# A change to a kernel

A Trainium2 kernel in raw Bass. Each change is traced through the code before it is run; then its result is given, and at the end why.

## The inputs

The reference program's inputs, by name, type and shape:

~~~text
L0_attn_a_x: float32 [2, 1024, 128]
L0_attn_a_Wq: float32 [128, 128]
L0_attn_a_Wk: float32 [128, 128]
L0_attn_a_Wv: float32 [128, 128]
L0_attn_a_Wo: float32 [128, 128]
L0_attn_b_fwd_a_logit: float32 [128]
L0_attn_b_fwd_Wx: float32 [128, 128]
L0_attn_b_fwd_bx: float32 [128]
L0_attn_b_fwd_Wgx: float32 [128, 128]
L0_attn_b_fwd_bgx: float32 [128]
L0_attn_b_fwd_Wga: float32 [128, 128]
L0_attn_b_fwd_bga: float32 [128]
L0_attn_b_fwd_Wo: float32 [128, 128]
L0_attn_b_fwd_bo: float32 [128]
L0_attn_b_bwd_a_logit: float32 [128]
L0_attn_b_bwd_Wx: float32 [128, 128]
L0_attn_b_bwd_bx: float32 [128]
L0_attn_b_bwd_Wgx: float32 [128, 128]
L0_attn_b_bwd_bgx: float32 [128]
L0_attn_b_bwd_Wga: float32 [128, 128]
L0_attn_b_bwd_bga: float32 [128]
L0_attn_b_bwd_Wo: float32 [128, 128]
L0_attn_b_bwd_bo: float32 [128]
L0_attn_b_ld_W: float32 [128, 128]
L0_attn_b_ld_b: float32 [128]
L0_ffn_weight: float32 [128, 128]
L0_ffn_alpha: float32 [1]
L0_ffn_bias: float32 [128]
L1_attn_a_Wq: float32 [128, 128]
L1_attn_a_Wk: float32 [128, 128]
L1_attn_a_Wv: float32 [128, 128]
L1_attn_a_Wo: float32 [128, 128]
L1_attn_a_bo: float32 [128]
L1_attn_b_W_query: float32 [16, 128, 8]
L1_attn_b_W_key: float32 [16, 128, 8]
L1_attn_b_W_val: float32 [16, 128, 8]
L1_attn_b_W_out: float32 [16, 8, 128]
L1_ffn_Wg: float32 [128, 8]
L1_ffn_We: float32 [128, 128]
L1_ffn_be: float32 [128]
~~~

## The kernel

This version passes the check below. Parts that the changes do not touch are left out, as marked.

~~~python
from contextlib import ExitStack
import numpy as np
import concourse.bass as bass
from concourse import mybir
ALU = mybir.AluOpType
ACT = mybir.ActivationFunctionType
AX = mybir.AxisListType
F32 = mybir.dt.float32
BF16 = mybir.dt.bfloat16
F16 = mybir.dt.float16
P = 128
B, S = 2, 1024
N = B * S
NC = N // 512
NT = N // P
H, D = 16, 8
SCALE = float(D) ** -0.5
LN_EPS = 1e-5
DEN_EPS = 1e-8
HALF = 16
QT = P - 1 - 2 * HALF
WT = -(-S // QT)
QW = WT * QT
KW = WT * P
# ... lines 25 to 30 left out
PAIRS = H // 2
KR = 48
ROW_PARTS = ((2, 1, 0, 1, 0, 0), (0, 1, 2, 0, 1, 0))
GROUPS = 4
# ... lines 35 to 38 left out
AHEAD_W = 5
WG = ((0, 4), (4, 4), (8, 3))
OW = 3 * QT
# ... lines 42 to 47 left out
def build(nc, xT, weights, biases, wg, out, stages=8):
    with ExitStack() as ctx:
        def sb(name, shape, dt=F32):
# ... lines 51 to 61 stand in the diff
        wide = ctx.enter_context(nc.psum_tensor("wide", [P, 6, 512], F32))
        def bk(i):
            return wide[:, i, :] if i < 6 else bank[i - 6][:, :]
        x = sb("x", [P, N])
        xcsq = sb("xcsq", [P, 2 * N])
        xc, sq = xcsq[:, 0:N], xcsq[:, N:2 * N]
# ... lines 68 to 90 left out
        aT = sq
        xwin = xcsq[:, 0:B * KW].rearrange("p (b t k) -> p b t k", b=B, t=WT)
        scr = sb("scr", [P, B * KW + 3 * (KW + QW) // 2 + 1])
        kf = scr[:, 0:B * KW]
        partw = scr[:, B * KW:].bitcast(BF16)
        partk = partw[:, 0:3 * KW].rearrange("p (n c) -> p n c", n=3)
        partq = partw[:, 3 * KW:3 * (KW + QW)].rearrange("p (n c) -> p n c", n=3)
        ptw = scr[:, 0:4 * QW].rearrange("p (n c) -> p n c", n=4)
        ow = scr[:, 4 * QW:4 * QW + 4 * OW].rearrange("p (n c) -> p n c", n=4)
        kopw = big[:, 0:PAIRS * B * KW // 2].bitcast(BF16).rearrange("p (n c) -> p n c", n=PAIRS)
        kop = big[:, 0:4 * N].bitcast(BF16).rearrange("p (n c) -> p n c", n=PAIRS)
        ptf = big[:, 4 * N:6 * N].rearrange("p (n c) -> p n c", n=PTS)
        partf = big[:, 4 * N:4 * N + 3072].bitcast(BF16).rearrange("p (n i c) -> p n i c", n=2, i=3)
        of = big[:, 6 * N:6 * N + 512].rearrange("p (n c) -> p n c", n=4)
        denf = big[0:4 * H, 6 * N + 512:6 * N + 1024].rearrange("p (n c) -> p n c", n=4)
        rdenf = big[0:4 * H, 6 * N + 1024:6 * N + 1536].rearrange("p (n c) -> p n c", n=4)
        res = sb("res", [P, 3, 512])
        diag = res[:, 0:2, :].rearrange("p n (t c) -> p n t c", c=P)
        KQs = sb("KQs", [P, PAIRS * B * QW], BF16)
        qopw = KQs[:, :].rearrange("p (n c) -> p n c", n=PAIRS)
        qop = KQs[:, 0:PAIRS * N].rearrange("p (n c) -> p n c", n=PAIRS)
        nmf = sb("nmf", [P, 4, 4])
# ... lines 113 to 118 stand in the diff
        q0f = sb("q0f", [P, B])
        q0m = sb("q0m", [P, B, H])
        o = PAIRS * B * KW // 2
        s0 = big[0:H, o:o + B * WT * P].rearrange("p (b t k) -> p b t k", b=B, t=WT)
        s0s = sb("s0s", [H, B, 4])
        s0t = sb("s0t", [P, B, WT, H])
        o0 = sb("o0", [H, B, H, D + 1])
        o0s = sb("o0s", [H, B, D + 1])
        z0 = sb("z0", [H, B, H, D])
        q0x = sb("q0x", [H, B, 3])
        q0o = sb("q0o", [P, B])
        rg = big[:, 0:3 * N].rearrange("p (n t) -> p n t", n=3)
        rb = big[:, 3 * N:7 * N].rearrange("p (n t) -> p n t", n=2)
        rc = xcsq
        mgb = big[:, 4 * N:5 * N]
# ... lines 134 to 143 left out
        ln_const, win_const, moe_const = sem("ln_const"), sem("win_const"), sem("moe_const")
        q0_const = sem("q0_const")
        tw = sem("tw")
        tw_sum = sem("tw_sum")
        ea_ready = sem("ea_ready")
        x_new = sem("x_new")
# ... lines 150 to 155 left out
        part2, part3, part_v = sem("part2"), sem("part3"), sem("part_v")
        partw_out = [sem(f"partw_out{i}") for i in range(2)]
        q0_max = sem("q0_max")
        opw_in = [sem(f"opw_in{i}") for i in range(16)]
        wx_ready, wx_read = sem("wx_ready"), sem("wx_read")
        ws_ready, ws_exp = sem("ws_ready"), sem("ws_exp")
        wv_done = sem("wv_done")
        w_den, w_in, w_rden = sem("w_den"), sem("w_in"), sem("w_rden")
# ... lines 164 to 170 stand in the diff
        nm_first, nm_split, nm_turned = sem("nm_first"), sem("nm_split"), sem("nm_turned")
        nm_out = [sem(f"nm_out{i}") for i in range(4)]
        nm_in = [sem(f"nm_in{i}") for i in range(8)]
        pv_done, pv_evac = sem("pv_done"), sem("pv_evac")
        o_out = [sem(f"o_out{i}") for i in range(4)]
        o_in = [sem(f"o_in{i}") for i in range(4)]
        o_den, o_eps, o_rden = sem("o_den"), sem("o_eps"), sem("o_rden")
        rb_mm = sem("rb_mm")
        g0 = sem("g0")
        g0v = sem("g0v")
        g0a = sem("g0a")
# ... lines 182 to 198 left out
        QCH = ((0, 5), (5, 5), (10, 1))
# ... lines 200 to 207 left out
        CHUNKS_W = B * (len(QCH) + 2 * len(WG))
        QK_W = B * (len(QCH) + len(WG))
        FULL_CHUNKS = [(i, 2 * b + y) for b in range(B) for i in "kqv" for y in range(2)]
        CBUF = 3
# ... lines 212 to 221 left out
        def place(i):
            blk, h = i // H, i % H
            return blk // 2, blk % 2, h // 2, 64 * (h % 2), h
# ... lines 225 to 235 left out
        def _(sp):
            for c in range(NC):
                sp.dma_start(xch(x, c), xT[:, 512 * c:512 * c + 512]).then_inc(x_loaded, 16)
                sp.wait_ge(x_loaded, 16 * (c + 1))
# ... lines 240 to 245 stand in the diff
            def windowed_attention():
                def store(b, k):
# ... lines 248 to 267 stand in the diff
                    rows = mw_dram[u, 0:2 * WT, 0:QT].rearrange("(a y) q -> a y q", a=2)
                    sp.dma_start(qopw[r + KR:r + KR + 2, p, QW * b:QW * b + QW].rearrange("a (y q) -> a y q", q=QT),
                                 rows).then_inc(nm_in[u % 8], 16)
                def heads_out(u):
                    b, p, r, h = place_w(u)
                    sp.wait_ge(pv_evac, u + 1)
                    sp.dma_start(ow_dram[b, h, :, :].rearrange("r (c q) -> c r q", c=4),
                                 ow[:, u % 4, :]).then_inc(o_out[u % 4], 16)
                def batch_in(b):
                    for j in range(4):
                        sp.wait_ge(o_out[j], 16 * H * (b + 1) // 4)
                    sp.dma_start(denw[:, b, :], ow_dram[b, :, D, 0:S].rearrange("h (g q) -> h g q", g=8)).then_inc(w_den, 16)
                    sp.dma_start(aT[:, S * b:S * b + S], ow_dram[b, :, 0:D, 0:S]).then_inc(w_in, 16)
                for b in range(B):
# ... lines 282 to 294 stand in the diff
                        shift(u - 1)
                    if u == 1:
                        load_group(2)
                load_group(3)
                for u in range(UNITS):
                    if u + AHEAD_W - 1 < UNITS:
                        turned(u + AHEAD_W - 1, mw_dram[u + AHEAD_W - 1, :, :])
                    if u + AHEAD_W - 2 < UNITS:
                        shift(u + AHEAD_W - 2)
# ... lines 304 to 310 left out
                heads_out(UNITS - 1)
                batch_in(1)
# ... lines 313 to 324 stand in the diff
                    b, p0 = g // GROUPS, g % GROUPS * 2
                    for odd in range(2):
                        for k in range(2):
                            load_full(b, k, odd, p0, p0 + 2, 2 * g + odd)
                for b in range(B):
# ... lines 330 to 337 stand in the diff
                for k in range(2):
                    sp.wait_ge(part_out[k], 96 * 2 * layer)
                def shift(i):
                    s = s0 + i
                    b, y, p, r, h = place(i)
                    sp.wait_ge(nm_out[s % 4], 16 * (s // 4 + 1))
                    at = S * b + 512 * y
                    sp.dma_start(qop[r + KR:r + KR + 2, p, at:at + 512],
                                 m_dram[i, 0:8, :].rearrange("(a c) q -> a (c q)", a=2)).then_inc(nm_in[s % 8], 16)
                def heads_out(i):
                    s = s0 + i
# ... lines 349 to 361 stand in the diff
                        shift(i - 1)
                load_group(1)
                for i in range(SLOTS):
# ... lines 365 to 367 left out
                        shift(i + AHEAD - 2)
                    if i in LOADS:
# ... lines 370 to 379 stand in the diff
                    if layer == 0:
                        windowed_attention()
                    else:
                        full_attention(layer)
            for c in range(NC):
                sp.wait_ge(x_new, NC * (nst - 1) + c + 1)
                sp.dma_start(out[:, 512 * c:512 * c + 512], xch(x, c)).then_inc(stored, 16)
            sp.wait_ge(stored, 16 * NC)
        @block.gpsimd
        def _(pool):
            n = [0]
            def step(ins):
                n[0] += 1
                ins.then_inc(c_steps, 1)
                pool.wait_ge(c_steps, n[0])
            def select(v, op, fill, base, pattern, cm):
                step(pool.affine_select(out=v, in_=v, compare_op=op, fill=fill, base=base, pattern=pattern,
                                        channel_multiplier=cm))
            step(pool.memset(meanw[:, :], 1.0 / P))
            step(pool.memset(epsc[:, :], LN_EPS))
            step(pool.memset(ones[:, :], 1.0))
            step(pool.memset(ident[:, :], 0.0))
            select(ident[:, :], ALU.not_equal, 1.0, 0, [[-1, P]], 1)
# ... lines 403 to 408 stand in the diff
            select(hmask[:, :], ALU.is_ge, 0.0, D - 1, [[D, H]], -1)
            step(pool.memset(hmaskT[:, :, :], 1.0))
# ... lines 411 to 418 stand in the diff
            step(pool.memset(maskq[:, :, :], 0.0))
            select(maskq[:, :, 0:P - 1], ALU.is_ge, NEG, 0, [[0, WT], [1, P - 1]], -1)
            select(maskq[:, :, 0:P - 1], ALU.is_ge, NEG, 2 * HALF, [[0, WT], [-1, P - 1]], 1)
            select(maskq[:, :, 0:P - 1], ALU.is_gt, NEG, -HALF, [[QT, WT], [1, P - 1]], 0)
            select(maskq[:, :, 0:P - 1], ALU.is_gt, NEG, S + HALF, [[-QT, WT], [-1, P - 1]], 0)
            step(pool.memset(maskk[:, :, :], 0.0))
            select(maskk[:, :, :], ALU.is_ge, NEG, 0, [[0, WT], [-1, QT]], 1)
            select(maskk[:, :, :], ALU.is_ge, NEG, 2 * HALF, [[0, WT], [1, QT]], -1)
            select(maskk[:, :, :], ALU.is_gt, NEG, -HALF, [[QT, WT], [0, QT]], 1)
            select(maskk[:, :, :], ALU.is_gt, NEG, S + HALF, [[-QT, WT], [0, QT]], -1)
            select(maskk[:, :, :], ALU.is_gt, 0.0, P - 1, [[0, WT], [0, QT]], -1)
            pool.drain().then_inc(win_const, 1)
            step(pool.memset(tri[:, :], 1.0))
            select(tri[:, :], ALU.is_ge, 0.0, 0, [[1, P]], -1)
            step(pool.memset(keep[:, :, :], 1.0))
            step(pool.memset(keep[:, :, 0:1], 0.0))
            for e in range(E):
                step(pool.memset(rank[:, :, e:e + 1], float(E - e)))
            step(pool.memset(sel[:, :, :], 1.0))
            select(sel[:, :, :], ALU.is_ge, 0.0, 0, [[P, 4], [1, P]], -D)
            select(sel[:, :, :], ALU.is_ge, 0.0, D - 1, [[-P, 4], [-1, P]], D)
            step(pool.memset(selw[:, :, :], 0.0))
            select(selw[:, :, :].rearrange("p g (h d) -> p g h d", d=D), ALU.not_equal, 1.0, 0,
                   [[-1, 8], [-8, H], [0, D]], 1)
            pool.drain().then_inc(moe_const, 1)
            def split_shift(s, nm, rows):
                n = nm.shape[1]
                first, second = nms[0:rows, s % 4, 0:n], nms[0:rows, s % 4, n:2 * n]
# ... lines 447 to 451 left out
            if nst > 0:
                for u in range(UNITS):
                    pool.wait_ge(wx_read, len(WG) * (u + 1))
# ... lines 455 to 464 stand in the diff
                        split_shift(UNITS + n, nmf[:, n % 4, :], P)
        @block.tensor
        def _(pe):
            def mm(o, l, r, start=True, stop=True, **kw):
                return nc.tensor.matmul(o, l, r, start=start, stop=stop, **kw)
            def layernorm(k):
                def mean(c):
                    if k == 0:
                        pe.wait_ge(x_loaded, 16 * (c + 1))
                    else:
                        pe.wait_ge(x_new, NC * (k - 1) + c + 1)
                    if c >= 2:
                        pe.wait_ge(ln_cent, NC * k + c - 1)
                    mm(bk(LN_MEAN[c]), meanw[:, :], xch(x, c)).then_inc(ln_mean, 1)
# ... lines 479 to 485 left out
                def spread(c):
# ... lines 487 to 489 left out
                    mm(bk(LN_STD[c]), ones[:, :], res[:, c % 2, :]).then_inc(ln_b, 1)
# ... lines 491 to 495 left out
            def ternary():
                pe.wait_ge(tw, 1)
                mm(bk(6)[:, 0:1], ones[:, :], ts_[:, 0:1]).then_inc(tw_sum, 1)
            def project_window():
# ... lines 500 to 503 left out
                for n, (kind, b, mov, cols, at) in enumerate(chunks()):
                    if n >= CBUF:
                        was, count = free[n - CBUF]
                        if was == "v":
                            pe.wait_ge(part_v, count)
# ... lines 509 to 520 left out
            def project_full(layer):
                done = []
                for n, (kind, c, m) in enumerate(halves(layer)):
# ... lines 524 to 531 left out
                    if kind == "v":
                        for t in range(4 * c, 4 * c + 4):
                            ins = mm(o[:, (t - 4 * c) * P:(t - 4 * c + 1) * P], xnt(t), wn)
                        done.append(("v", NC * (layer - 1) + c + 1))
                    else:
# ... lines 537 to 560 stand in the diff
                        ins = mm(bk(7)[0:H, 160 * b:160 * b + H * (D + 1)], s0t[:, b, t, :],
# ... lines 562 to 570 stand in the diff
                cols = maskk[:, :, :].rearrange("p t k -> p (t k)")[:, 0:512]
# ... lines 572 to 581 stand in the diff
                    if g == 0 and u % H % 4 < 2:
                        pe.wait_ge(opw_in[2 * (4 * (u // H) + u % H // 4) + u % 2], 32)
                    if n >= 3:
                        pe.wait_ge(wx_read, n - 2)
                    mm(bk(g)[0:QT, 0:k * P], identb[0:QT, 0:QT],
                       maskq[0:QT, t:t + k, :].rearrange("p t k -> p (t k)"))
                def maximum(u, g, y):
                    b, p, r, h = place_w(u)
                    t = WG[g][0]
                    q0, k0 = QW * b + QT * y, KW * b + P * y
                    ins = mm(bk(g)[0:QT, (y - t) * P:(y - t + 1) * P], qopw[r:r + KR, p, q0:q0 + QT],
                             kopw[r:r + KR, p, k0:k0 + P], start=False, stop=True, skip_group_check=True)
                    if y == t + WG[g][1] - 1:
                        ins.then_inc(wx_ready, 1)
# ... lines 596 to 601 stand in the diff
                        pe.wait_ge(ws_exp, n - 2)
                    mm(bk(3 + g)[:, 0:k * QT], identb[:, :], maskk[:, t:t + k, :].rearrange("p t k -> p (t k)"))
                def scores(u, g, y):
                    b, p, r, h = place_w(u)
                    t = WG[g][0]
                    q0, k0 = QW * b + QT * y, KW * b + P * y
                    ins = mm(bk(3 + g)[:, (y - t) * QT:(y - t + 1) * QT], kopw[r:r + KR + 2, p, k0:k0 + P],
                             qopw[r:r + KR + 2, p, q0:q0 + QT], start=False, stop=True, skip_group_check=True)
                    if y == t + WG[g][1] - 1:
                        ins.then_inc(ws_ready, 1)
# ... lines 612 to 617 stand in the diff
                        for c in range(4):
                            y = 3 * c + j
                            if y < WT:
# ... lines 621 to 633 stand in the diff
                            mask_maximum(u + AHEAD_W, g)
                        for y in range(t, t + k):
                            scores(u, g, y)
                            if ahead:
                                maximum(u + AHEAD_W, g, y)
# ... lines 639 to 641 left out
            def full_attention(layer):
# ... lines 643 to 646 left out
                def maximum(i, c, half):
                    n = 4 * (n0 + i) + c
                    b, y, p, r, h = place(i)
                    if c == 0 and half == 0:
                        if y == 0 and h % 4 < 2:
                            pe.wait_ge(op_in[2 * (GROUPS * b + h // 4) + h % 2], 32 * layer)
# ... lines 653 to 659 left out
                def scores(i, t):
# ... lines 661 to 667 left out
                    mm(bk(4 + n % 3), kop[r:r + KR + 2, p, k0:k0 + P],
                       qop[r:r + KR + 2, p, q0:q0 + 512]).then_inc(sc_ready, 1)
# ... lines 670 to 699 left out
            def project_out_window():
# ... lines 701 to 710 left out
                pe.wait_ge(g0v, 16)
                for c in range(NC):
                    pe.wait_ge(at_out, c + 1)
                    mm(bk(4 + c), w("wo0"), xch(aT, c)).then_inc(o_mm, 1)
            def project_out(layer):
# ... lines 716 to 724 left out
                def project(c):
                    pe.wait_ge(at_out, NC * layer + c + 1)
                    mm(bk(4 + c), w("wo%d" % layer), xch(aT, c)).then_inc(o_mm, 1)
# ... lines 728 to 732 left out
            def ffn(k):
                pe.wait_ge(tw, 5)
                for c in range(NC):
                    pe.wait_ge(xn_ready, NC * (1 + 2 * k) + c + 1)
                    mm(bk(4 + c), tern[:, :], xn(c)).then_inc(f_mm, 1)
            def recurrent():
                pe.wait_ge(xn_ready, NC * 3)
                n = 0
                for d in range(2):
                    p = "fb"[d]
                    for c in range(NC):
# ... lines 744 to 747 left out
                        mm(bk(c), w(p + "_x"), rg[:, 0, 512 * c:512 * c + 512]).then_inc(r_pe, 1)
                    for c in range(NC):
# ... lines 750 to 753 left out
                        mm(bk(4 + 2 * (n % 2)), w(p + "_gx"), u).then_inc(r_pe, 1)
                        mm(bk(5 + 2 * (n % 2)), w(p + "_ga"), u).then_inc(r_pe, 1)
                        n += 1
                pe.wait_ge(r_dve, R_SCAN)
                for c in range(NC):
                    mm(bk(c), w("f_o"), rg[:, 1, 512 * c:512 * c + 512], stop=False)
                    mm(bk(c), w("b_o"), rg[:, 2, 512 * c:512 * c + 512], start=False).then_inc(r_pe, 1)
                for c in range(NC):
                    pe.wait_ge(r_act, R_GELU2 + c + 1)
                    mm(bk(4 + c), w("ld"), rb[:, 0, 512 * c:512 * c + 512]).then_inc(r_pe, 1)
            def moe(k):
                pe.wait_ge(xn_ready, NC * (6 + 2 * k))
                for t in range(NT):
                    ins = mm(bk(0)[:, t * E:(t + 1) * E], xnt(t), wgs[:, :])
                ins.then_inc(m_pe, 1)
                for c in range(NC):
                    mm(bk(4 + c), w("we"), xn(c)).then_inc(m_pe, 1)
                pe.wait_ge(moe_const, 1)
                pe.wait_ge(m_dve, M_DVE * k + 10)
                mm(bk(1)[:, 0:P], tri[:, :], moh[:, :]).then_inc(m_pe, 1)
                mm(bk(2)[:, 0:P], ones[:, :], moh[:, :]).then_inc(m_pe, 1)
                for c in range(NC):
                    pe.wait_ge(m_dve, M_DVE * k + 17 + c + 1)
                    mm(bk(c), ones[:, :], res[:, c % 2, :]).then_inc(m_pe, 1)
            pe.wait_ge(ln_const, 1)
            for stage in range(nst):
                layernorm(stage)
                if stage == 0:
# ... lines 782 to 788 stand in the diff
                    ffn(stage // 2)
                if stage == 2:
# ... lines 791 to 798 left out
        def _(act):
# ... lines 800 to 812 left out
            def project_window():
                act.wait_ge(xn_ready, NC)
                for b in range(B):
                    act.copy(xwin[:, b, :, P - 1:P],
                             xp[:, b, HALF:HALF + 1].unsqueeze(1).broadcast_to((P, WT, 1))).then_inc(win_ready, 1)
# ... lines 818 to 822 left out
                for n, (kind, b, _, cols, at) in enumerate(chunks()):
                    src = bk(n % CBUF)[:, 0:cols]
                    act.wait_ge(proj_mm, n + 1)
                    if kind == "v":
                        fn(V[:, at:at + cols // P, :, 0:D], src.rearrange("p (t h d) -> p t h d", h=H, d=D),
                           ACT.Copy).then_inc(part_v, 1)
                    else:
# ... lines 830 to 838 left out
                        fn(o[:, 0, :], src, ACT.Copy).then_inc(part1, 1)
# ... lines 840 to 845 left out
            def project_full(layer):
# ... lines 847 to 851 left out
                for n, (kind, c, m) in enumerate(halves(layer), 3 * NC * (layer - 1)):
                    act.wait_ge(fp_mm, n + 1)
                    src = bk(4 + n % CBUF)
                    if kind == "v":
                        fn(V[:, 4 * c:4 * c + 4, :, 0:D], src.rearrange("p (t h d) -> p t h d", h=H, d=D),
                           ACT.Copy).then_inc(fp_v, 1)
                    else:
# ... lines 859 to 861 left out
                        fn(partf[:, k, 0, 512 * (c % 2):512 * (c % 2) + 512], src, ACT.Copy).then_inc(fp_first, 1)
                    if before:
                        second(*before)
                    before = (k, c, m) if kind != "v" else None
# ... lines 866 to 877 stand in the diff
                        ins = fn(dst, src, ACT.Exp, bias=s0s[:, b, 1:2], scale=SCALE)
                    ins.then_inc(g0a, 1)
            def windowed_attention():
                for k in range(2):
                    act.wait_ge(partw_out[k], 96 * B)
                def weights(u, g):
# ... lines 884 to 888 left out
                    fn(ptw[:, u % 4, QT * t:QT * (t + k)], bk(3 + g)[:, 0:k * QT], ACT.Exp,
                       scale=SCALE).then_inc(ws_exp, 1)
# ... lines 891 to 901 left out
            def full_attention(layer):
                s0 = UNITS + (layer - 1) * SLOTS
                n0 = (layer - 1) * SLOTS
                def weights(i, t):
# ... lines 906 to 909 left out
                    fn(ptf[:, n % PTS, :], bk(4 + n % 3), ACT.Exp, scale=SCALE).then_inc(sc_exp, 1)
# ... lines 911 to 922 left out
            def recurrent():
# ... lines 924 to 940 left out
                for d in range(2):
                    for c in range(NC):
                        at = 512 * (NC * d + c)
# ... lines 944 to 975 left out
        def _(dve):
# ... lines 977 to 981 left out
            def layernorm(k):
# ... lines 983 to 993 left out
                def normalise(c):
                    dve.wait_ge(ln_b, NC * k + c + 1)
                    tt(xn(c), xch(xc, c), bk(LN_STD[c]), ALU.mult).then_inc(xn_ready, 1)
# ... lines 997 to 999 left out
            def ternary():
                nc.vector.tensor_reduce(ts_[:, 0:1], w("tern"), AX.X, ALU.add,
                                        apply_absolute_value=True).then_inc(tw, 1)
                dve.wait_ge(tw_sum, 1)
                nc.vector.tensor_scalar(ts_[:, 1:2], bk(6)[:, 0:1], 1.0 / (P * P), 0.7,
                                        ALU.mult, ALU.mult).then_inc(tw, 1)
                dve.wait_ge(tw, 2)
                nc.vector.tensor_scalar(ts_[:, 2:3], ts_[:, 1:2], -1.0, None, ALU.mult).then_inc(tw, 1)
                dve.wait_ge(tw, 3)
                nc.vector.tensor_scalar(tg[:, 0, :], w("tern"), ts_[:, 1:2], bcol("alpha"), ALU.is_gt, ALU.mult)
                nc.vector.tensor_scalar(tg[:, 1, :], w("tern"), ts_[:, 2:3], bcol("alpha"), ALU.is_lt,
                                        ALU.mult).then_inc(tw, 1)
                dve.wait_ge(tw, 4)
                tt(tern[:, :], tg[:, 0, :], tg[:, 1, :], ALU.subtract).then_inc(tw, 1)
            def project_window():
# ... lines 1015 to 1019 left out
                def third(m, r, o):
                    dve.wait_ge(part2, m + 1)
                    tt(o[:, 2, :], r, o[:, 1, :], ALU.subtract).then_inc(part3, 1)
                before = None
                m = 0
                for n, (kind, b, _, cols, at) in enumerate(chunks()):
                    if kind != "v":
                        o, r = (partk if kind == "k" else partq)[:, :, at:at + cols], res[:, m % CBUF, 0:cols]
                        dve.wait_ge(part1, m + 1)
                        if m >= CBUF:
                            dve.wait_ge(part3, m - CBUF + 1)
                        tt(r, bk(n % CBUF)[:, 0:cols], o[:, 0, :], ALU.subtract).then_inc(residue, 1)
# ... lines 1032 to 1037 left out
            def project_full(layer):
# ... lines 1039 to 1043 left out
                for n, (kind, c, m) in enumerate(halves(layer), 3 * NC * (layer - 1)):
# ... lines 1045 to 1048 left out
                            dve.wait_ge(fp_third, m - 2)
                        tt(res[:, m % 3, :], bk(4 + n % CBUF), partf[:, k, 0, 512 * (c % 2):512 * (c % 2) + 512],
                           ALU.subtract).then_inc(fp_res, 1)
# ... lines 1052 to 1077 stand in the diff
                    tt(o0[:, b, :, :], bk(7)[0:H, 160 * b:160 * b + H * (D + 1)].rearrange("p (h d) -> p h d", h=H),
                       hmaskT[:, :, :], ALU.mult).then_inc(g0v, 1)
                    dve.wait_ge(g0v, k + 1)
                    nc.vector.tensor_reduce(o0s[:, b, :], o0[:, b, :, :].rearrange("p h d -> p d h"), AX.X,
                                            ALU.add).then_inc(g0v, 1)
                    dve.wait_ge(g0v, k + 2)
                    nc.vector.reciprocal(s0s[:, b, 2:3], o0s[:, b, D:D + 1]).then_inc(g0v, 1)
                    dve.wait_ge(g0v, k + 3)
                    nc.vector.tensor_scalar(o0s[:, b, 0:D], o0s[:, b, 0:D], s0s[:, b, 2:3], None,
                                            ALU.mult).then_inc(g0v, 1)
                    dve.wait_ge(g0v, k + 4)
# ... lines 1089 to 1096 stand in the diff
                    dve.wait_ge(nm_out[s % 4], 16 * (s // 4))
                nc.vector.transpose(nmt[:, s % 4, :], nms[:, s % 4, :]).then_inc(nm_turned, 1)
            def windowed_attention():
                def maximum(u, g):
                    t, k = WG[g]
                    dve.wait_ge(wx_ready, len(WG) * u + g + 1)
                    nc.vector.tensor_reduce(nmw[0:QT, u % 4, t:t + k],
                                            bk(g)[0:QT, 0:k * P].rearrange("p (t k) -> p t k", k=P),
                                            AX.X, ALU.max, negate=True).then_inc(wx_read, 1)
                def reciprocal(b):
                    dve.wait_ge(w_den, 16 * (b + 1))
                    nc.vector.reciprocal(denw[:, b, :], denw[:, b, :]).then_inc(w_rden, 1)
                for u in range(UNITS):
                    for g in range(len(WG)):
# ... lines 1111 to 1116 stand in the diff
                reciprocal(1)
            def full_attention(layer):
                s0 = UNITS + (layer - 1) * SLOTS
                def maximum(i, c):
# ... lines 1121 to 1123 left out
                    nc.vector.tensor_reduce(nmf[:, (s0 + i) % 4, c:c + 1],
                                            wide[:, k:k + 2, :].rearrange("p g c -> p (g c)"), AX.X, ALU.max,
                                            negate=True).then_inc(mx_read, 1)
                for i in range(SLOTS):
                    for c in range(4):
# ... lines 1129 to 1135 stand in the diff
            def reciprocal(layer, blk):
                dve.wait_ge(o_den, 16 * (NC * (layer - 1) + blk + 1))
                d = denf[:, blk, :]
                if layer == 1:
                    nc.vector.tensor_scalar(d, d, DEN_EPS, None, ALU.add).then_inc(o_eps, 1)
                    dve.wait_ge(o_eps, blk + 1)
                nc.vector.reciprocal(rdenf[:, blk, :], d).then_inc(o_rden, 1)
            def add_projection(layer, stage):
                for c in range(NC):
                    if layer == 0:
                        dve.wait_ge(w_in, 16 * (c // 2 + 1))
                    else:
                        dve.wait_ge(o_in[c], 64 * layer)
                    dve.wait_ge(rb_mm, NC * layer + c + 1)
                    tt(xch(aT, c), xch(aT, c), bk(c), ALU.mult).then_inc(at_out, 1)
                    if layer == 0 and c == 2:
                        dve.wait_ge(at_out, 3)
                        nc.vector.tensor_copy(aT.rearrange("p (b s) -> p b s", b=B)[:, :, 0:1],
                                              q0o[:, :].unsqueeze(2)).then_inc(g0v, 1)
                for c in range(NC):
                    dve.wait_ge(o_mm, NC * layer + c + 1)
                    if layer == 1:
                        nc.vector.scalar_tensor_tensor(xch(x, c), bk(4 + c), bcol("bo"), xch(x, c), ALU.add,
                                                       ALU.add).then_inc(x_new, 1)
                    else:
                        tt(xch(x, c), bk(4 + c), xch(x, c), ALU.add).then_inc(x_new, 1)
            def ffn(k):
                for c in range(NC):
                    dve.wait_ge(f_mm, NC * k + c + 1)
                    nc.vector.scalar_tensor_tensor(xch(x, c), bk(4 + c), bcol("ffn_b"), xch(x, c), ALU.add,
                                                   ALU.add).then_inc(x_new, 1)
            def recurrent():
# ... lines 1168 to 1172 left out
                for d in range(2):
                    for c in range(NC):
                        at = 512 * (NC * d + c)
# ... lines 1176 to 1180 left out
                for d in range(2):
                    for c in range(NC):
                        at = 512 * (NC * d + c)
# ... lines 1184 to 1187 left out
                for d in range(2):
                    for b in range(B):
                        at = N * d + S * b
# ... lines 1191 to 1204 left out
                for c in range(NC):
# ... lines 1206 to 1209 left out
                    tt(xch(x, c), y, xch(x, c), ALU.add).then_inc(x_new, 1)
            def moe(k):
# ... lines 1212 to 1243 left out
                m(tt(mgate[:, :], mst[:, 5, :], mst[:, 3, :], ALU.mult))
# ... lines 1245 to 1249 left out
                for c in range(NC):
                    dve.wait_ge(m_act, M_ACT * k + 2 + c)
                    y = xch(xc, c)
                    nc.vector.scalar_tensor_tensor(y, bk(4 + c), bcol("be"), xch(mgb, c), ALU.add,
                                                   ALU.mult).then_inc(m_y, 1)
                    dve.wait_ge(m_y, NC * k + c + 1)
                    tt(xch(x, c), y, xch(x, c), ALU.add).then_inc(x_new, 1)
            dve.wait_ge(ln_const, 1)
            for stage in range(nst):
                layernorm(stage)
                if stage == 0:
# ... lines 1261 to 1267 stand in the diff
                    ffn(stage // 2)
                if stage == 2:
                    recurrent()
# ... lines 1271 to 1277 left out
def kernel(**inputs):
# ... lines 1279 to 1281 left out
    def rows(name):
# ... lines 1283 to 1292 left out
    bs.update(ld_b=a["L0_attn_b_ld_b"], ffn_b=a["L0_ffn_bias"], bo=a["L1_attn_a_bo"], be=a["L1_ffn_be"],
              alpha=np.repeat(a["L0_ffn_alpha"], P))
# ... lines 1295 to 1306 left out
~~~

## The check

Each version is built for the chip and then run in the instruction-level simulator with its race detector on. The run must end, and the outputs must be finite and agree with the reference within bounds. A version can fail by a data race, a semaphore race, a deadlock, NaN or inf, wrong values, a read of memory that it has not written, or a refusal by the build. The simulator fills memory that was never written with NaN and refuses most reads of bytes that still belong to an earlier tile.

## Change 1, to the kernel above

~~~diff
--- before.py
+++ after.py
@@ -51,11 +51,12 @@
             return ctx.enter_context(nc.sbuf_tensor(name, shape, dt))
         def sem(name):
             return ctx.enter_context(nc.semaphore(name))
-        qw_dram = nc.dram_tensor("qw_dram", (6, D, H, B * QW), BF16).ap()
-        kw_dram = nc.dram_tensor("kw_dram", (6, D, H, B * KW), BF16).ap()
+        qw_dram = nc.dram_tensor("qw_dram", (KR, H, B * QW), BF16).ap()
+        kw_dram = nc.dram_tensor("kw_dram", (KR + 2, H, B * KW), BF16).ap()
         mw_dram = nc.dram_tensor("mw_dram", (UNITS, 32, P), BF16).ap()
         ow_dram = nc.dram_tensor("ow_dram", (B, H, 32, 4 * OW), F32).ap()
-        kq_dram = nc.dram_tensor("kq_dram", (2, 6, D, H, N), BF16).ap()
+        qf_dram = nc.dram_tensor("qf_dram", (KR, H, N), BF16).ap()
+        kf_dram = nc.dram_tensor("kf_dram", (KR + 2, H, N), BF16).ap()
         m_dram = nc.dram_tensor("m_dram", (SLOTS, 32, P), BF16).ap()
         o_dram = nc.dram_tensor("o_dram", (4, H, 4, 32, P), F32).ap()
         bank = [ctx.enter_context(nc.psum_tensor(f"bank{i}", [P, 512], F32)) for i in range(2)]
@@ -113,6 +114,7 @@
         nms = sb("nms", [P, 4, 32], BF16)
         nmt = sb("nmt", [P, 4, 32], BF16)
         nmw = sb("nmw", [P, 4, WT])
+        onesb = sb("onesb", [P, 2 * H * B * KW // P], BF16)
         sel = sb("sel", [4 * H, 4, P])
         selw = sb("selw", [P, 8, P])
         denw = sb("denw", [P, B, P])
@@ -164,7 +166,7 @@
         fp_mm, fp_first, fp_res = sem("fp_mm"), sem("fp_first"), sem("fp_res")
         fp_second, fp_third, fp_v = sem("fp_second"), sem("fp_third"), sem("fp_v")
         part_out = [sem(f"part_out{i}") for i in range(2)]
-        ones_rows = sem("ones_rows")
+        ones_rows, ones_out = sem("ones_rows"), sem("ones_out")
         op_in = [sem(f"op_in{i}") for i in range(4 * GROUPS)]
         sc_ready, sc_exp = sem("sc_ready"), sem("sc_exp")
         mx_ready, mx_read = sem("mx_ready"), sem("mx_read")
@@ -240,6 +242,11 @@
             sp.dma_start(W[:, :, :], weights).then_inc(w_loaded, 16)
             sp.dma_start(bias[:, :], biases).then_inc(w_loaded, 16)
             sp.dma_start(wgs[:, :], wg).then_inc(w_loaded, 16)
+            sp.wait_ge(ones_rows, 1)
+            for dram in (kw_dram, kf_dram):
+                cols = dram.shape[2] * H * 2 // P
+                sp.dma_start(dram[KR:KR + 2, :, :].rearrange("r h c -> (r h c)").rearrange("(p c) -> p c", c=cols),
+                             onesb[:, 0:cols]).then_inc(ones_out, 16)
             def turned(s, dst):
                 sp.wait_ge(nm_turned, s + 1)
                 sp.dma_start(dst.rearrange("j (g q) -> g j q", g=4), nmt[:, s % 4, :]).then_inc(nm_out[s % 4], 16)
@@ -248,20 +255,18 @@
                     sp.wait_ge(part3, 2 * len(WG) * b + len(WG) * (2 - k))
                     for j, i in enumerate(ROW_PARTS[k]):
                         if k:
-                            dst, src = qw_dram[j, :, :, QW * b:QW * b + QW], partq[:, i, :]
+                            dst, src = qw_dram[j * D:j * D + D, :, QW * b:QW * b + QW], partq[:, i, :]
                         else:
-                            dst, src = kw_dram[j, :, :, KW * b:KW * b + KW], partk[:, i, :]
+                            dst, src = kw_dram[j * D:j * D + D, :, KW * b:KW * b + KW], partk[:, i, :]
                         sp.dma_start(dst.rearrange("d h c -> h d c"), src).then_inc(partw_out[k], 16)
                 def load_group(g):
                     b, p0 = g // 4, g % 4 * 2
                     for odd in range(2):
                         r, h = 64 * odd, slice(2 * p0 + odd, 2 * p0 + 4, 2)
-                        sp.dma_start(kopw[r:r + KR, p0:p0 + 2, KW * b:KW * b + KW],
-                                     kw_dram[:, :, h, KW * b:KW * b + KW].rearrange("a d h t -> (a d) h t")
-                                     ).then_inc(opw_in[2 * g + odd], 16)
+                        sp.dma_start(kopw[r:r + KR + 2, p0:p0 + 2, KW * b:KW * b + KW],
+                                     kw_dram[:, h, KW * b:KW * b + KW]).then_inc(opw_in[2 * g + odd], 16)
                         sp.dma_start(qopw[r:r + KR, p0:p0 + 2, QW * b:QW * b + QW],
-                                     qw_dram[:, :, h, QW * b:QW * b + QW].rearrange("a d h t -> (a d) h t")
-                                     ).then_inc(opw_in[2 * g + odd], 16)
+                                     qw_dram[:, h, QW * b:QW * b + QW]).then_inc(opw_in[2 * g + odd], 16)
                 def shift(u):
                     b, p, r, h = place_w(u)
                     sp.wait_ge(nm_out[u % 4], 16 * (u // 4 + 1))
@@ -282,13 +287,14 @@
                     for k in (1, 0):
                         store(b, k)
                     if b == 0:
-                        sp.wait_ge(win_const, 1)
+                        sp.wait_ge(ones_out, 32)
                         for k in range(2):
                             sp.wait_ge(partw_out[k], 96)
                         load_group(0)
                         load_group(1)
                 for k in range(2):
                     sp.wait_ge(partw_out[k], 96 * B)
+                sp.wait_ge(win_const, 1)
                 for u in range(AHEAD_W - 1):
                     turned(u, mw_dram[u, :, :])
                     if u:
@@ -313,12 +319,13 @@
             def store_full(layer, b, k):
                 sp.wait_ge(fp_third, 8 * (layer - 1) + 4 * b + 2 * k + 2)
                 for j, i in enumerate(ROW_PARTS[k]):
-                    dst = kq_dram[k, j, :, :, S * b:S * b + S].rearrange("d h c -> h d c")
+                    dst = (qf_dram if k else kf_dram)[j * D:j * D + D, :, S * b:S * b + S].rearrange("d h c -> h d c")
                     sp.dma_start(dst, partf[:, k, i, :]).then_inc(part_out[k], 16)
             def load_full(b, k, odd, p0, p1, group):
-                dst, r = qop if k else kop, 64 * odd
-                src = kq_dram[k, :, :, 2 * p0 + odd:2 * p1:2, S * b:S * b + S].rearrange("a d h t -> (a d) h t")
-                sp.dma_start(dst[r:r + KR, p0:p1, S * b:S * b + S], src).then_inc(op_in[group], 16)
+                dst, src, rows = (qop, qf_dram, KR) if k else (kop, kf_dram, KR + 2)
+                r = 64 * odd
+                sp.dma_start(dst[r:r + rows, p0:p1, S * b:S * b + S],
+                             src[:, 2 * p0 + odd:2 * p1:2, S * b:S * b + S]).then_inc(op_in[group], 16)
             def full_attention(layer):
                 s0 = UNITS + (layer - 1) * SLOTS
                 def load_group(g):
@@ -330,8 +337,6 @@
                     for k in range(2):
                         store_full(layer, b, k)
                     if b == 0:
-                        if layer == 1:
-                            sp.wait_ge(ones_rows, 2)
                         for k in range(2):
                             sp.wait_ge(part_out[k], 96 * (2 * layer - 1))
                         load_group(0)
@@ -349,13 +354,13 @@
                     sp.wait_ge(pv_evac, s + 1)
                     sp.dma_start(o_dram[i // H, i % H, :, :, :].rearrange("c r q -> (c r) q"),
                                  of[:, s % 4, :]).then_inc(o_out[s % 4], 16)
-                def block_in(blk):
+                def sums_in(blk):
                     for j in range(4):
                         sp.wait_ge(o_out[j], 16 * (s0 + H * (blk + 1)) // 4)
                     sp.dma_start(denf[:, blk, :], o_dram[blk, :, :, D, :].rearrange("h c q -> c h q")).then_inc(o_den, 16)
-                    for c in range(4):
-                        at = 512 * blk + P * c
-                        sp.dma_start(aT[:, at:at + P], o_dram[blk, :, c, 0:D, :]).then_inc(o_in[blk], 16)
+                def block_in(blk, c):
+                    at = 512 * blk + P * c
+                    sp.dma_start(aT[:, at:at + P], o_dram[blk, :, c, 0:D, :]).then_inc(o_in[blk], 16)
                 for i in range(AHEAD - 1):
                     turned(s0 + i, m_dram[i, :, :])
                     if i:
@@ -370,10 +375,15 @@
                         load_group(LOADS[i])
                     if i:
                         heads_out(i - 1)
-                        if i % H == 0:
-                            block_in(i // H - 1)
+                    if i >= H:
+                        if i % H == 2:
+                            sums_in(i // H - 1)
+                        elif 3 <= i % H < 7:
+                            block_in(i // H - 1, i % H - 3)
                 heads_out(SLOTS - 1)
-                block_in(3)
+                sums_in(3)
+                for c in range(4):
+                    block_in(3, c)
             for stage in range(nst):
                 if stage in (0, 4, 6):
                     layer = {0: 0, 4: 1, 6: 2}[stage]
@@ -403,6 +413,7 @@
             step(pool.memset(xp[:, :, 0:HALF], 0.0))
             step(pool.memset(xp[:, :, HALF + S:PADW], 0.0))
             pool.drain().then_inc(ln_const, 1)
+            pool.memset(onesb[:, :], 1.0).then_inc(ones_rows, 1)
             step(pool.memset(V[:, :, :, D:D + 1], 1.0))
             step(pool.memset(hmask[:, :], 1.0))
             select(hmask[:, :], ALU.is_ge, 0.0, 0, [[-D, H]], 1)
@@ -411,8 +422,6 @@
             select(hmaskT[:, :, :], ALU.is_equal, 0.0, 0, [[-1, H], [0, D + 1]], 1)
             step(pool.memset(s0[:, :, :, :], 0.0))
             pool.drain().then_inc(q0_const, 1)
-            for r in (32, 96):
-                step(pool.memset(kopw[r:r + 32, :, :], 1.0))
             step(pool.memset(nms[:, :, :], 0.0))
             step(pool.memset(identb[:, :], 0.0))
             select(identb[:, :], ALU.not_equal, 1.0, 0, [[-1, P]], 1)
@@ -455,10 +464,6 @@
                     split_shift(u, nmw[0:QT, u % 4, :], QT)
             for layer in (1, 2):
                 if nst > 2 * layer + 2:
-                    if layer == 1:
-                        pool.wait_ge(x_new, NC * 3)
-                        for r in (32, 96):
-                            pool.memset(kop[r:r + 32, :, :], 1.0).then_inc(ones_rows, 1)
                     for i in range(SLOTS):
                         n = (layer - 1) * SLOTS + i
                         pool.wait_ge(mx_read, 4 * (n + 1))
@@ -537,24 +542,23 @@
                         ins = mm(o, wn, xn(c))
                         done.append((kind, m + 1))
                     ins.then_inc(fp_mm, 1)
-            def query_zero():
-                pe.wait_ge(q0_const, 1)
-                pe.wait_ge(g0v, 1)
-                pe.wait_ge(part3, QK_W)
-                pe.wait_ge(part_v, CHUNKS_W - QK_W)
-                for b in range(B):
-                    for t in range(0, WT, 5):
-                        k = min(5, WT - t)
-                        cols = kf[:, b * KW + t * P:b * KW + (t + k) * P].rearrange("p (t k) -> p t k", k=P)
-                        ins = mm(bk(3 * b + t // 5)[0:H, 0:k * QT].rearrange("p (t k) -> p t k", k=QT),
-                                 q0m[:, b, :], cols[:, :, HALF:HALF + QT])
-                    ins.then_inc(g0, 1)
+            def zero_scores(b):
+                if b:
+                    pe.wait_ge(g0a, 1)
+                for t in range(0, WT, 5):
+                    k = min(5, WT - t)
+                    cols = kf[:, b * KW + t * P:b * KW + (t + k) * P].rearrange("p (t k) -> p t k", k=P)
+                    ins = mm(bk(3 + t // 5)[0:H, 0:k * QT].rearrange("p (t k) -> p t k", k=QT),
+                             q0m[:, b, :], cols[:, :, HALF:HALF + QT])
+                ins.then_inc(g0, 1)
+            def zero_turn():
                 pe.wait_ge(g0a, 2)
                 for b in range(B):
                     for t in range(WT):
                         ins = nc.tensor.transpose(bk(6)[:, (b * WT + t) * H:(b * WT + t + 1) * H],
                                                   s0[:, b, t, :], ident[0:H, 0:H])
                 ins.then_inc(g0, 1)
+            def zero_values():
                 pe.wait_ge(g0v, 4)
                 for b in range(B):
                     for t in range(WT):
@@ -562,9 +566,10 @@
                                  V[:, b * WT + t, :, :].rearrange("p h d -> p (h d)"),
                                  start=(t == 0), stop=(t == WT - 1))
                 ins.then_inc(g0, 1)
+            def zero_column():
                 pe.wait_ge(g0v, 14)
                 for b in range(B):
-                    ins = mm(bk(6)[:, 400 + b:401 + b], z0[:, b, :, :].rearrange("p h d -> p (h d)"),
+                    ins = mm(bk(7)[:, 400 + b:401 + b], z0[:, b, :, :].rearrange("p h d -> p (h d)"),
                              ones[0:H, 0:1])
                 ins.then_inc(g0, 1)
             def keep_busy(count, o):
@@ -572,10 +577,12 @@
                 for _ in range(count):
                     mm(o, identb[:, :], cols)
             def windowed_attention():
-                pe.wait_ge(g0v, 15)
+                pe.wait_ge(part3, QK_W)
+                pe.wait_ge(part_v, CHUNKS_W - QK_W)
                 pe.wait_ge(win_const, 1)
+                pe.wait_ge(tw, 2)
                 keep_busy(2, bk(6))
-                keep_busy(2, bk(7))
+                keep_busy(20, bk(7))
                 def mask_maximum(u, g):
                     n = len(WG) * u + g
                     t, k = WG[g]
@@ -596,6 +603,8 @@
                 def mask_scores(u, g):
                     n = len(WG) * u + g
                     t, k = WG[g]
+                    if u == 0:
+                        pe.wait_ge(g0a, 2)
                     if g == 0:
                         pe.wait_ge(nm_in[u % 8], 16 * (u // 8 + 1))
                     if n >= 3:
@@ -612,6 +621,10 @@
                 def values(u):
                     b, p, r, h = place_w(u)
                     pe.wait_ge(ws_exp, len(WG) * (u + 1))
+                    if u == 0:
+                        pe.wait_ge(g0v, 4)
+                    if u == 1:
+                        pe.wait_ge(g0v, 15)
                     if u >= 2:
                         pe.wait_ge(pv_evac, u - 1)
                     for j in range(3):
@@ -621,13 +634,25 @@
                                 ins = mm(bk(6 + u % 2)[32 * c:32 * c + D + 1, QT * j:QT * j + QT],
                                          V[:, b * WT + y, h, :], ptw[:, u % 4, QT * y:QT * y + QT])
                     ins.then_inc(wv_done, 1)
+                pe.wait_ge(q0_const, 1)
+                pe.wait_ge(g0v, 1)
                 for u in range(AHEAD_W):
                     for g, (t, k) in enumerate(WG):
                         mask_maximum(u, g)
                         for y in range(t, t + k):
                             maximum(u, g, y)
+                        keep_busy(1, bk(7))
+                    if u == 0:
+                        zero_scores(0)
+                    if u == 2:
+                        zero_scores(1)
+                    if u == 3:
+                        zero_turn()
+                zero_values()
                 for u in range(UNITS):
                     ahead = u + AHEAD_W < UNITS
+                    if u == 1:
+                        zero_column()
                     for g, (t, k) in enumerate(WG):
                         mask_scores(u, g)
                         if ahead:
@@ -782,7 +807,6 @@
                     pe.wait_ge(w_loaded, 48)
                     project_window()
                     ternary()
-                    query_zero()
                     windowed_attention()
                     project_out_window()
                 if stage in (1, 3):
@@ -866,12 +890,12 @@
                 for k in range(2):
                     act.wait_ge(part_out[k], 96 * 2 * layer)
             def query_zero():
-                act.wait_ge(g0v, 3)
                 for b in range(B):
+                    act.wait_ge(g0v, 2 + b)
                     for t in range(0, WT, 5):
                         k = min(5, WT - t)
                         n = min(k * QT, S - t * QT)
-                        src = bk(3 * b + t // 5)[0:H, 0:n]
+                        src = bk(3 + t // 5)[0:H, 0:n]
                         dst = s0[:, b, t:t + k, HALF:HALF + QT] if n == k * QT else s0[:, b, t, HALF:HALF + n]
                         if n == k * QT:
                             src = src.rearrange("p (t k) -> p t k", k=QT)
@@ -1052,26 +1076,28 @@
                     if before:
                         third(*before)
                     before = (k, c, m) if kind != "v" else None
-            def query_zero():
+            def zero_heads():
                 dve.wait_ge(part1, QK_W)
                 dve.wait_ge(q0_const, 1)
                 for b in range(B):
                     ins = nc.vector.tensor_scalar(q0m[:, b, :], hmask[:, :], q0f[:, b:b + 1], None, ALU.mult)
                 ins.then_inc(g0v, 1)
-                for b in range(B):
-                    dve.wait_ge(g0, b + 1)
-                    for t in range(0, WT, 5):
-                        c = min(5 * QT, S - t * QT)
-                        ins = nc.vector.tensor_reduce(q0x[:, b, t // 5:t // 5 + 1],
-                                                      bk(3 * b + t // 5)[0:H, 0:c], AX.X, ALU.max)
-                    ins.then_inc(q0_max, 1)
-                    dve.wait_ge(q0_max, 1 + 2 * b)
-                    nc.vector.tensor_reduce(s0s[:, b, 0:1], q0x[:, b, :], AX.X, ALU.max).then_inc(q0_max, 1)
-                    dve.wait_ge(q0_max, 2 + 2 * b)
-                    nc.vector.tensor_scalar(s0s[:, b, 1:2], s0s[:, b, 0:1], -SCALE, None, ALU.mult).then_inc(g0v, 1)
+            def zero_maximum(b):
+                dve.wait_ge(g0, b + 1)
+                for t in range(0, WT, 5):
+                    c = min(5 * QT, S - t * QT)
+                    ins = nc.vector.tensor_reduce(q0x[:, b, t // 5:t // 5 + 1],
+                                                  bk(3 + t // 5)[0:H, 0:c], AX.X, ALU.max)
+                ins.then_inc(q0_max, 1)
+                dve.wait_ge(q0_max, 1 + 2 * b)
+                nc.vector.tensor_reduce(s0s[:, b, 0:1], q0x[:, b, :], AX.X, ALU.max).then_inc(q0_max, 1)
+                dve.wait_ge(q0_max, 2 + 2 * b)
+                nc.vector.tensor_scalar(s0s[:, b, 1:2], s0s[:, b, 0:1], -SCALE, None, ALU.mult).then_inc(g0v, 1)
+            def zero_turned():
                 dve.wait_ge(g0, 3)
                 nc.vector.tensor_copy(s0t[:, :, :, :].rearrange("p b t h -> p (b t h)"),
                                       bk(6)[:, 0:B * WT * H]).then_inc(g0v, 1)
+            def zero_divide():
                 dve.wait_ge(g0, 4)
                 k = 4
                 for b in range(B):
@@ -1089,8 +1115,9 @@
                     tt(z0[:, b, :, :], hmaskT[:, :, 0:D], o0s[:, b, 0:D].unsqueeze(1).broadcast_to((H, H, D)),
                        ALU.mult).then_inc(g0v, 1)
                     k += 5
+            def zero_out():
                 dve.wait_ge(g0, 5)
-                nc.vector.tensor_copy(q0o[:, :], bk(6)[:, 400:400 + B]).then_inc(g0v, 1)
+                nc.vector.tensor_copy(q0o[:, :], bk(7)[:, 400:400 + B]).then_inc(g0v, 1)
             def turn(s):
                 dve.wait_ge(nm_split, s + 1)
                 if s >= 4:
@@ -1111,6 +1138,16 @@
                         maximum(u, g)
                         if g == 0 and u:
                             turn(u - 1)
+                        if u == AHEAD_W + 1 and g == 0:
+                            zero_out()
+                    if u == 0:
+                        zero_maximum(0)
+                    if u == 2:
+                        zero_maximum(1)
+                    if u == 3:
+                        zero_turned()
+                    if u == AHEAD_W:
+                        zero_divide()
                     if u == H + 10:
                         reciprocal(0)
                 turn(UNITS - 1)
@@ -1129,7 +1166,7 @@
                         maximum(i, c)
                         if c == 0 and i:
                             turn(s0 + i - 1)
-                    if i % H == 4 and i > H:
+                    if i % H == 6 and i > H:
                         reciprocal(layer, i // H - 1)
                 turn(s0 + SLOTS - 1)
                 reciprocal(layer, 3)
@@ -1261,7 +1298,7 @@
                     dve.wait_ge(w_loaded, 48)
                     project_window()
                     ternary()
-                    query_zero()
+                    zero_heads()
                     windowed_attention()
                     add_projection(0, 0)
                 if stage in (1, 3):
~~~

### Trace

1. Hunks in order.
- DRAM: `qw_dram`/`qf_dram` have 48 rows, `kw_dram`/`kf_dram` have 50.
- New SBUF `onesb` [128,704] BF16; new semaphore `ones_out`.
- SP: waits `ones_rows` 1, then writes rows 48:50 of both K tensors.
- SP windowed: `store` and `load_group` re-indexed; waits moved.
- SP full: `store_full` and `load_full` re-indexed; `ones_rows` 2 gone; `block_in` split and spread over slots.
- Pool: memsets of `kopw` and `kop` gone, memset of `onesb` added.
- PE: `query_zero` split into four parts inside `windowed_attention`; banks 3..5 instead of 0..5; column result in bank 7; more `keep_busy`.
- ACT: `query_zero` waits per batch, banks 3..5.
- DVE: `query_zero` split into five; `reciprocal` moves from slot 4 to slot 6.

2. Shapes. QT=95, WT=11, QW=1045, KW=1408. Rows 48:50 of `kw_dram` hold 2·16·2816=90112 elements, and 128·704 is the same. For `kf_dram`, 2·16·2048=65536=128·512. `j * D:j * D + D` with j 0..5 covers 0..47. Loads match as (50,2,1408), (48,2,1045) and, in the full layers, (rows, p1-p0, 1024). `onesb` costs 1408 bytes per partition; the total cannot be formed from the printed lines, and the growth is small.

3. Who writes the ones before they are read? `pool.memset(onesb[:, :], 1.0).then_inc(ones_rows, 1)` precedes `sp.wait_ge(ones_rows, 1)`. The two DMAs bring `ones_out` to 32, and SP waits for 32 before the first `load_group`. As the Trainium skill's DMA page states, only the full count means the data landed, and 32 is the full count of both. The `kf_dram` load comes later on SP after the same wait. PE gets the rows through `opw_in` 32 (or `op_in` 32·layer) before `maximum`, and `scores` follows on PE. Rows 50..63 lose their writer, but `scores` reads `r:r + KR + 2` only. Closed.

4. Removed waits. `win_const` before the loads guarded the pool's `kopw` memset, now gone; `s0` starts at column 11264, just where `kopw` ends. SP still waits `win_const` before `turned`. The `kop` memset waited on `x_new`; now rows 48:50 come in the same DMA as rows 0:48, behind `part_out`, so their order against earlier users of `big` is that of those rows.

5. PE entry. Does the loss of `g0v` 15 expose banks 0..2 to the projection's readers? `part3` 12 (QK_W=2·6) and `part_v` 6 are waited first; `third` needs `part2`, and the residue precedes it on DVE, so bank reads are finished. Bank 6 was read by DVE for `ts_[:, 1:2]`; `pe.wait_ge(tw, 2)` covers it. `keep_busy` needs `identb` and `maskk`, covered by `win_const`.

6. Zero-query by hand. `zero_heads` gives `g0v` 1. PE does u=0 maxima, then `zero_scores(0)` into banks 3,4,5 (475, 475, 95 columns), `g0`=1. DVE after its u=0 maxima does `zero_maximum(0)`, `g0v`=2. ACT exps batch 0, `g0a`=1. After u=2 PE waits `g0a` 1 before overwriting banks 3..5: both the DVE reads and the ACT reads of batch 0 are behind it. DVE after u=2 takes `g0` 2, `g0v`=3; ACT `g0a`=2. After u=3 `zero_turn` writes 352 columns of bank 6, `g0`=3; DVE copies, `g0v`=4.

7. Does PE stall on DVE in a circle there? `mask_maximum(3, 0)` has n=9 and waits `wx_read` 7; (3,2) waits 9, met by DVE's u=2 maxima. `zero_turn` waits `g0a` 2, which needs `zero_scores(1)`, already issued. u=4 waits `wx_read` up to 12, from DVE u=3, whose operands PE has produced. No cycle.

8. Second half. `zero_values` waits `g0v` 4, writes bank 7, `g0`=4. PE main u=0 issues maxima of 5; DVE after u=5 runs `zero_divide`, ten increments, `g0v`=14. PE u=1 starts with `zero_column` waiting 14, so the o0 read of bank 7 is finished; `g0`=5. DVE at u=6, g=0 needs `maximum(6, 0)` from PE u=1, after the column matmul, then `zero_out` gives 15. `values(1)`, next user of bank 7, waits 15; `values(0)` on bank 6 waits 4. The printed code leaves out where `values` is called; PE has issued `maximum(6, 0)` in any placement after the scores of unit 1.

9. Overlays. `ptw` (columns 0..4179 of `scr`) covers `kf`. Could ACT write `ptw` before `zero_scores(1)` reads `kf`? `weights(0, g)` needs `ws_ready`, issued by PE after `zero_scores(1)`; matmuls complete in program order by the skill's TensorE page. `mask_scores` for u=0 waits `g0a` 2, so banks 3..5 are free of DVE and ACT. Closed.

10. The u=0 scores need `nm_in[0]`: SP issues `shift(0)` after `turned(1)`, needing DVE `turn(1)` at its u=2, g=0. That precedes the blocking `zero_maximum(1)`, which is itself served. At DVE u=5, `turn(4)` needs only pool and `nm_out[0]`. No cycle.

11. Full layers. `sums_in` runs at i=18,34,50 and `block_in` at 19..22 and so on, c 0..3; block 3 follows the loop. DVE reciprocal moves to 22,38,54. SP at i=18 has passed `turned` two units further than at 16, and DVE two units further too, so a lead that worked for 16/20 works for 18/22; `heads_out(17)` shifts by two alike.

12. Can `o_out[0]` ≥ 16·(s0+16)/4 now be met by the newer store of slot 16, issued before the wait? Slot 16 writes `of[:, 0]`, which slot 12's store was reading; the evacuation's wait stands in unprinted lines. Reuse of that buffer has to wait for the earlier store, and SP saw `pv_evac` before issuing slot 16. With that wait the count was already reached; the printed lines show no contrary order. `o_in[blk]` still gets 4·16=64.

13. Weighing. No printed line gives a fault. The riskiest new access is the reuse of banks 3..5 and 7 by the interleaved zero-query; `pe.wait_ge(g0a, 1)`, `g0a` 2 and `g0v` 14/15 close it. Residual doubt lies in the `o_out` wait and in SBUF space. The forecast is a pass.

Verdict before the run: it passes the check (chance of passing: 85 in 100).

### Result

The version passed the check. It also gave the right result on a Trainium2 chip.

## Why change 1 passed

A near version failed with a data race:

~~~text
PsumBankConflict: PSUM bank conflict (core 0): PE WRITE(bank0) and the earlier DVE READ(bank0) both use PSUM bank 0, partitions 0-31, and nothing orders them: the earlier instruction is DVE instruction #64 and engine PE is only synchronized with DVE instructions through #63.
Prior Instruction I-18044 : DVE TensorScalarPtr wait:S[tw_sum]>=1 out=[dt.float32@ts__set+1:[[4, 128], [1, 1]]] in=[dt.float32@bank0_set:[[512, 128], [1, 1]], 0.00006103515625, 0.7] op0=AluOpType.mult reverse0=False op1=AluOpType.mult reverse1=False apply_transpose=False is_tensor_scalar_addr=False is_scalar_tensor_tensor=False is_tensor_tensor_scan=False negate_second_output=False  update:S[tw]++1
[cut]
~~~

From that version to this one:

~~~diff
--- before.py
+++ after.py
@@ -581,4 +581,5 @@
                 pe.wait_ge(part_v, CHUNKS_W - QK_W)
                 pe.wait_ge(win_const, 1)
+                pe.wait_ge(tw, 2)
                 keep_busy(2, bk(6))
                 keep_busy(20, bk(7))
~~~

A place that one missing line breaks is PE's entry to `windowed_attention`, where `keep_busy(2, bk(6))` overwrites bank 6, the PSUM tensor that the message calls `bank0`. Just before, `ternary` puts its sum into `bk(6)[:, 0:1]`, and DVE reads it in the `tensor_scalar` whose `then_inc(tw, 1)` makes `tw` 2.

In the kernel before the change PE first met `pe.wait_ge(g0v, 1)` in `query_zero` and then `pe.wait_ge(g0v, 15)`. DVE issues both increments after `ternary`, so they covered that read. The change moves them behind `keep_busy`. The waits on `part3` and `part_v` do not cover the read: DVE's `part3` work comes before `ternary`, and `part_v` counts ACT copies. `pe.wait_ge(tw, 2)` covers it.

The near version lacks only that line. Its message names the DVE instruction waiting on `tw_sum` and reading `bank0`, #64, with PE synchronized through #63. #63 is likely the `tensor_reduce` behind `pe.wait_ge(tw, 1)`. The PE instruction is cut from the message; it is likely the first `keep_busy` matmul.

The deciding rule, that two engines on one PSUM bank and the same partitions must be ordered, comes from the message. The Trainium skill's PSUM page agrees, per bank and 32-partition quadrant. The near version on a chip: not run.

The trace in hindsight. The forecast was right. Step 5 decided it: it names DVE's read of bank 6 for `ts_[:, 1:2]` and closes it with `pe.wait_ge(tw, 2)`, the line whose absence made the near version fail. Step 8 rested on left-out lines for where `values` is called, and step 12 on an unprinted wait for the reuse of `of`; step 2 left the SBUF total open. The pass settles these three doubts for the build and the simulator, and the chip run gave the right result. Step 13 ranked banks 3..5 and 7 as riskiest, while the near failure was on bank 6.

To carry over. When a change moves a late wait behind new or earlier PSUM writes, list every read by another engine that the old wait also covered, including reads from an unrelated routine such as `ternary`, and find the wait that now orders each one.
